# A change to a kernel

A Trainium2 kernel in raw Bass. Each change is traced through the code before it is run; then its result is given, and at the end why.

## The inputs

From the reference program:

~~~python
kernel_name = 'mk_flamingo_gated_d1_seqx_r4_c88f54'
~~~

The reference program's inputs, by name, type and shape:

~~~text
x: float32 [32, 112, 256]
ctx_1024: float32 [32, 375, 256]
g_xattn: float32 [1]
g_ffn: float32 [1]
L0_xattn_Wq: float32 [256, 256]
L0_xattn_bq: float32 [256]
L0_xattn_Wk: float32 [256, 256]
L0_xattn_bk: float32 [256]
L0_xattn_Wv: float32 [256, 256]
L0_xattn_bv: float32 [256]
L0_xattn_Wo: float32 [256, 256]
L0_xattn_bo: float32 [256]
L0_xattn_w1: float32 [64, 3]
L0_xattn_b1: float32 [64]
L0_xattn_w2: float32 [64, 64]
L0_xattn_b2: float32 [64]
L0_xattn_w3: float32 [1, 64]
L0_xattn_b3: float32 [1]
L0_ffn_w_gate: float32 [1024, 256]
L0_ffn_w_up: float32 [1024, 256]
L0_ffn_w_down: float32 [256, 1024]
~~~

## The kernel

This version passes the check below. Parts that the changes do not touch are left out, as marked.

~~~python
import math
from contextlib import ExitStack
import concourse.bass as bass
from concourse import mybir
F32 = mybir.dt.float32
BF16 = mybir.dt.bfloat16
ALU = mybir.AluOpType
ACT = mybir.ActivationFunctionType
AX = mybir.AxisListType
B, SQ, SK, D = 32, 112, 375, 256
H, DK = 16, 16
P = 128
C = D // P
HG = P // DK
KC = 3
KR = P
KEYS = [min(KR, SK - c * KR) for c in range(KC)]
SKP = KC * KR
VW = 32
F = 1024
FC = F // P
DH = 64
LOG_T_MIN, LOG_T_MAX = math.log(0.1), math.log(10.0)
EPS = 1e-5
ROUND = 1.5 * 2.0 ** 23
FLT_MAX = 3.4028234663852886e38
TWO_ONES = 1.0 + 0x3F80 / 2.0 ** 23
PARTS = 3
K_STACK = [0, 1, 2, 0, 1, 0]
STACK = len(K_STACK) * DK
MROW = STACK
SLOTS = 8
RING = 4
KRING = 6
CRING = 6
VRING = 3
SRING = 8
K_AHEAD = 2
Q_AHEAD = 2
V_LAG = 2
BACK = 26
O_LAG = 4
P_LAG = 5
LN_GROUPS = [(0, 1), (1, 4), (4, 10)]
HOMED = 4
LN2 = math.log(2.0)
TILES = B * SQ // P
GROUP = 2
EARLY_TILES = 22
EARLY_GROUPS = EARLY_TILES // GROUP
TAILED = EARLY_GROUPS + 1
HRING, XRING, X_LAG, T_LAG, Y_LAG, YRING = 4, 8, 2, 3, 6, 4
HHRING = 4
ON_DVE = 7
XSC_MIN = 1e-5 * math.sqrt(EPS)
GROUPS = TILES // GROUP
TAIL = SLOTS * B + 2
def gated_block(nc, x_d, ctx_d, cst, out_d):
    qbounce = nc.dram_tensor("qbounce", (KRING, PARTS, DK * H, SQ), BF16).ap()
    x2_d = nc.dram_tensor("x2_dram", (B, SQ, D), F32).ap()
# ... lines 61 to 63 left out
    with es:
        def sb(name, shape, dt=F32):
            return es.enter_context(nc.sbuf_tensor(name, shape, dt))
        def ps(name, shape, dt=F32):
            return es.enter_context(nc.psum_tensor(name, shape, dt))
        def sem(name):
            return es.enter_context(nc.semaphore(name))
# ... lines 71 to 81 left out
        ctxt = sb("ctxt", [P, CRING, C, SK])
        xn, xnt = sb("xn", [SQ, D]), sb("xnt", [P, C, SQ])
        kp, qp = sb("kp", [P, 2, C, PARTS, SK], BF16), sb("qp", [P, 2, PARTS, C, SQ], BF16)
        kf, qf = sb("kf", [P, C, SK]), sb("qf", [P, C, SQ])
# ... lines 86 to 103 left out
        rl, on, onn, ong = sb("rl", [SQ, H]), sb("on", [SQ, D]), sb("onn", [SQ, D]), sb("ong", [SQ, D])
        ot = sb("ot", [P, C, SQ])
        xa, xm, x2 = sb("xa", [SQ, 2, D]), sb("xm", [SQ, 2, D]), sb("x2", [SQ, 2, D])
        xt = sb("xt", [P, 2, D])
        LN_REST = LN_GROUPS[-1][1]
        PAIRS = (B - LN_REST) // 2
        x_in_pt = pt[0:SQ, :, :, :].rearrange("s a c q -> s (a c q)")
        passing = [x2[:, :, :], xt[0:SQ, :, :], xm[:, :, :]]
        def x_row(b):
            return x_in_pt[:, b * D:(b + 1) * D]
        FW = D * F // P
# ... lines 115 to 125 left out
        xl = ctxt[:, 2:4].rearrange("p i c k -> p (i c k)")[:, 0:2 * GROUP * D].rearrange("p (i g d) -> p i g d", i=2, g=GROUP)
        fxn = ex[:, :, :].rearrange("p a k -> p (a k)")[:, 0:2 * GROUP * D].rearrange("p (i g d) -> p i g d", i=2, g=GROUP)
        fxq = qp[:, :, :, :, :].rearrange("p i r c q -> p (i r c q)")[:, 0:2 * GROUP * D].rearrange("p (i g d) -> p i g d", i=2, g=GROUP)
        in_kp = kp[:, :, :, :, :].rearrange("p i c r k -> p (i c r k)")
        in_kf = kf.ap().bitcast(BF16).rearrange("p c k -> p (c k)")
        in_ctx = ctxt.ap().bitcast(BF16).rearrange("p i c k -> p i (c k)")[:, 4]
        room_at = [0]
        def roomy(ring, elements, bf16=False):
            first = room_at[0]
            each = elements // 2 if bf16 else elements
            room_at[0] = first + ring * each
            view = room.ap().bitcast(BF16) if bf16 else room.ap()
            scale = 2 if bf16 else 1
            return [view[:, scale * (first + i * each):scale * (first + (i + 1) * each)] for i in range(ring)]
        sg, hh = roomy(2, F), roomy(HHRING, F)
        hr = roomy(HRING, F)
        hq, hqt = roomy(HRING, F, True), roomy(HRING, F, True)
        ty, yo, xr = roomy(2, D), roomy(YRING, D), roomy(XRING, D)
        def in_half(h):
            return slice(h * FW // 2, (h + 1) * FW // 2)
        def halves(n):
            return [slice(0, F // 2), slice(F // 2, F)] if n == TILES - 1 else [slice(0, F)]
        def step_of(n):
            return n // GROUP if n < TILES - GROUP else n - (TILES - GROUP) // GROUP
        def in_step(j):
            return [n for n in range(TILES) if step_of(n) == j]
        def need(k):
            return (P * k + P - 1) // SQ
        def xqt(k):
            slot = k % (GROUP * TAILED)
            home, at = (in_kp, slot) if slot < 17 else (in_kf, slot - 17) if slot < EARLY_TILES else (in_ctx, slot - EARLY_TILES)
            return home[:, at * D:(at + 1) * D].rearrange("p (c r) -> p c r", c=C)
        p_s = [ps(f"p_s{i}", [P, 2, 512]) for i in range(2)]
        p_t = [ps(f"p_t{i}", [P, 512]) for i in range(2)]
        p_o = ps("p_o", [P, 512])
        p_m = ps("p_m", [P, 512])
        RIDE, RIDE_H, RIDE_G = SK, H // 4 * SQ, H // 4 * SQ + 2 * H
        ride = [p_s[i][:, :, RIDE:RIDE + SQ] for i in range(2)]
        o_acc = p_o[:, 0:H // 4 * SQ].rearrange("p (g q) -> p g q", q=SQ)
        t_m = p_o.ap().bitcast(BF16)[0:PARTS * H, 2 * RIDE_H:2 * RIDE_H + SQ]
        t_h1 = p_o[0:DH, RIDE_H:RIDE_H + 2 * H]
        t_h2 = p_o[0:DH, RIDE_G:RIDE_G + 2 * H]
        t_h3 = p_o[:, RIDE_H:RIDE_H + 2 * H]
        OT_AT = 2
        V_AT = {6: (0, V_LAG), 7: (1, V_LAG), 0: (2, V_LAG + 1)}
        V_COPY_AT = {7: (0, V_LAG), 0: (1, V_LAG + 1), 1: (2, V_LAG + 1)}
        last_ride = p_t[1][:, 0:C * SQ].rearrange("p (c q) -> p c q", c=C)
        tail_ride = p_s[0][:, 1, 0:C * SQ].rearrange("p (c q) -> p c q", c=C)
        zero = p_t[0][:, 511:512]
        p_g, p_u = p_s[0], p_s[1]
        p_y = [p_o, p_m]
        def st_home(r, i):
            return p_s[1][:, i, :] if r + BACK >= TAIL and r % 2 == 1 else p_t[i][:, :]
        def ride_of(t, m5):
            return last_ride if m5 == B - 1 else tail_ride if t >= TAIL else ride[t % 2]
        def p_xq(i):
            home = p_s[0].ap().bitcast(BF16).rearrange("p b k -> p (b k)") if i < EARLY_GROUPS else p_t[1].ap().bitcast(BF16)
            return home[:, 0:GROUP * D].rearrange("p (g c r) -> p g c r", g=GROUP, c=C)
        s_wk, s_wq, s_w = sem("s_k_weights"), sem("s_q_weights"), sem("s_weights")
        s_bk, s_k = sem("s_k_bias"), sem("s_ident")
        s_xs = [sem(f"s_x_rows{i}") for i in range(len(LN_GROUPS))]
        s_xp = [sem(f"s_x_pairs{i}") for i in range(len(passing))]
        s_pbn, s_pag = sem("s_pairs_bn"), sem("s_pairs_aggr")
        s_kd = sem("s_k0_split_chain")
        s_ones = sem("s_ones_rows")
        s_xa, s_xm = [sem(f"s_xa{i}") for i in range(2)], [sem(f"s_xm{i}") for i in range(2)]
        s_x2d = [sem(f"s_x2_in_dram{i}") for i in range(2)]
        s_ctx = [sem(f"s_ctx{i}") for i in range(CRING)]
        s_pre, s_ln, s_lnq = sem("s_setup_dve"), sem("s_ln_dve"), sem("s_ln_sqrt")
        s_prp, s_pra = sem("s_setup_pool"), sem("s_setup_act")
        s_xn, s_xt, s_xtc = sem("s_xn"), sem("s_xt"), sem("s_xt_copied")
        s_kmm, s_kc, s_kx, s_kp2 = (sem(f"s_k_{i}") for i in ("projected", "copied", "split_chain", "split"))
        s_qmm, s_qc, s_qs, s_qx, s_qp2 = (sem(f"s_q_{i}") for i in ("projected", "copied", "summed", "split_chain", "split"))
        s_vmm, s_vc = sem("s_v_projected"), sem("s_v_copied")
        s_kst = [sem(f"s_kstack{i}") for i in range(KRING)]
        s_qst = [sem(f"s_qstack{i}") for i in range(KRING)]
        s_qd = sem("s_q_in_dram")
        s_s, s_max, s_e1, s_bn = sem("s_scores"), sem("s_max"), sem("s_exp1"), sem("s_bn")
        s_mp, s_mpx, s_mt, s_mtc, s_mrow = sem("s_m_split"), sem("s_m_chain"), sem("s_m_transposed"), sem("s_m_copied"), sem("s_m_rows")
        s_feat, s_fx, s_fr = sem("s_feats"), sem("s_feat_chain"), sem("s_feat_recip")
        s_h1, s_g1, s_h2, s_g2, s_h3, s_lt, s_ltx, s_c = (sem(f"s_mlp_{i}") for i in ("h1", "g1", "h2", "g2", "h3", "logt", "clip", "c"))
        s_st, s_e2, s_pv, s_oc = sem("s_scores_t"), sem("s_exp2"), sem("s_pv"), sem("s_o_copied")
        s_ob, s_rl, s_on, s_onx, s_ong = (sem(f"s_o_{i}") for i in ("back", "recip", "normed", "guard_chain", "guarded"))
        s_ott, s_otc, s_op, s_xb, s_x2 = sem("s_ot"), sem("s_ot_copied"), sem("s_o_projected"), sem("s_xb"), sem("s_x2")
        s_wl = [sem(f"s_f_weights{i}") for i in range(3)]
        s_gfl, s_abs, s_tot, s_tn, s_scl, s_fw = (sem(f"s_f_{i}") for i in (
            "gate_loaded", "abs_sums", "total", "totals_chain", "scaled", "levels"))
        s_xl2 = [sem(f"s_f_stat_tile{i}") for i in range(2)]
        s_sc0, s_raw, s_raw2, s_smallw = sem("s_f_scaled_by_pool"), sem("s_f_unclipped"), sem("s_f_unclipped_by_pool"), sem("s_setup_weights")
        s_zero = sem("s_zero_column")
        s_bn2, s_ln2, s_sq2 = sem("s_f_bn"), sem("s_f_ln"), sem("s_f_sqrt")
        s_gl = [sem(f"s_f_x_group{i}") for i in range(2)]
        s_ag, s_gx, s_gr, s_gq, s_gt, s_gc, s_gs = (sem(f"s_f_x_{i}") for i in ("means", "chain", "rounded", "quant", "transposed", "copied", "scales"))
        s_g, s_u, s_sg, s_h, s_hmx, s_hsc, s_hinv, s_hr, s_hq = (sem(f"s_f_{i}") for i in (
            "gated", "up", "silu", "h", "hmax", "hscale", "hinverse", "hround", "hquant"))
        s_ht = [sem(f"s_f_ht{i}") for i in range(HRING)]
        s_hd = sem("s_f_last_clip")
        s_y, s_ysc, s_yc, s_yo = (sem(f"s_f_{i}") for i in ("down", "yscale", "y_scaled", "y"))
        s_xr = [sem(f"s_f_residual{i}") for i in range(XRING)]
        s_out = [sem(f"s_f_out{i}") for i in range(YRING)]
        WEIGHTS = 11
        PRP_ONES, PRP_ROWS, PRP_LN2, PRP_VA = 1, 3, 4, 4 + VRING
        WQ, IDB, TGBO, W1B = 2, 3, 1, 4
        WRAW_AT, ABS_AT, TOT_AT, VA_AT = (6, 1, 3), ((13, 14), (9, 10), (11, 12)), 15, (20, 25, 26)
        SCALE_AT, UNCLIPPED_AT, CLIP_ROWS = ((17, 19), (16, 17), (20, 21)), ((25, 26), (18, 19), (24, 24)), 6
        PAIR_AT, PAIR_BN, PAIR_AGGR, ROWS_AT = 2, 10, 11, 9
        TN_TOT, TN_SCALE, TN_TGD = 2, 3, 4
        LN_DONE = 4 * len(LN_GROUPS)
        LN_VPE, LN_ALL = LN_DONE + 1, LN_DONE + 2
        LN_AT, LN_SQRT_AT, LN_RSTD_AT = (None, -16, -6), (None, -13, -4), (None, None, -4)
        FIRST_STACK, X2_AT = -10, -8
        REST_VAR, REST_SQRT, REST_RSTD = 6 * SLOTS + 6, 6 * SLOTS + 7, 7 * SLOTS + 1
        def ln_group(x):
            return next(i for i, (first, end) in enumerate(LN_GROUPS) if first <= x < end)
        def pair_at(t, lag):
            j, off = divmod(t - PAIR_AT - lag, 3)
            return j if off == 0 and 0 <= j < PAIRS else None
        def count(per_batch, n, extra=0):
            return per_batch * n + extra
        def ring_count(per_use, n, ring):
            return per_use * (n // ring + 1)
        ORDER = ["V2", "Q", "K0", "OP", "K1", "OB", "V0", "V1"]
        OF = {"Q": Q_AHEAD, "V0": -V_LAG, "V1": -V_LAG, "V2": -V_LAG - 1, "OP": -P_LAG, "K0": K_AHEAD, "K1": K_AHEAD, "OB": -O_LAG}
        FIRST, FIRST_KEYS = 2, {-16: (0, 0), -14: (0, 1), -12: (1, 0), -10: (1, 1)}
        def k_home(f, c):
            return p_t[c] if f < FIRST else p_m
        def active(piece, n):
            return 0 <= n + OF[piece] < B
        def emptied(piece, n):
            b = n + OF[piece]
            return {
                "Q": (s_qc, count(1, b, 1)),
                "V0": (s_vc, count(3, b, 1)), "V1": (s_vc, count(3, b, 2)), "V2": (s_vc, count(3, b, 3)),
                "K0": (s_kc, count(2, b, 1)), "K1": (s_kc, count(2, b, 2)),
                "OB": (s_on, count(1, b, 1)), "OP": (s_x2, count(1, b, 1)),
            }[piece]
        def before(piece, n):
            at = ORDER.index(piece)
            while n >= -K_AHEAD:
                at -= 1
                if at < 0:
                    n, at = n - 1, SLOTS - 1
                if n >= -K_AHEAD and active(ORDER[at], n) and not (ORDER[at] in ("K0", "K1") and n + K_AHEAD < FIRST):
                    return emptied(ORDER[at], n)
            return None
        def exps_done(t, i):
            return 2 * t + i + 1
        def pair_of(n):
            return n % 2 == 0 and 2 <= n <= B
        def roomy_row(n):
            return pair_of(n) and n < B
        def queries_at(n):
            return 0 if roomy_row(n - 1) else 1
        def turned(t):
            n, p = divmod(t, SLOTS)
            x = n + 1 + Q_AHEAD if p == 7 and pair_of(n) else n + Q_AHEAD if p == 0 and not pair_of(n - 1) else B
            return x if 0 <= x < B else None
        BETWEEN = {SLOTS * (B + 3) + 4: 0, SLOTS * (B + 3) + 6: 1, SLOTS * (B + 3) + 7: 2, SLOTS * (B + 4) + 1: 3, SLOTS * (B + 4) + 2: 4, SLOTS * (B + 4) + 5: 5, SLOTS * (B + 5) + 4: 6, SLOTS * (B + 6) + 4: 7}
        X_AT, SQ_AT = TAIL, 9
        VAR_AT, SQRT_AT, RSTD_AT, RSTD_LATE = SLOTS * B + 6, SLOTS * B + 7, SLOTS * (B + 3) + 2, 18
        IDLE = {TILES: 2, TILES + 3: 1}
        LATE_AT = {10: TAILED, 13: TAILED + 1}
        def stat_slot(b):
            n = b + P_LAG + 2
            return SLOTS * n + 5 if n > B - 2 else SLOTS * (n + n % 2) + 7
        def stat_load_slot(b):
            return SLOTS * (b + P_LAG + 1) + 6 if b + P_LAG + 2 > B - 2 else SLOTS * (b + P_LAG + 2)
        def group_at(t, lag):
            i, odd = divmod(t - X_AT - lag, 2)
            return i if odd == 0 and 0 <= i < TAILED else None
        def timeline(slot, tile):
            for t in range(-SLOTS * K_AHEAD, SLOTS * (B + P_LAG + 1) + 7):
                slot(t)
                if t in BETWEEN:
                    tile(BETWEEN[t])
            for s in range(len(BETWEEN), TILES + Y_LAG + 3):
                tile(s)
        block = es.enter_context(nc.Block())
        @block.sync
        def _(sp):
            def load_ctx(b):
                sp.dma_start(ctxt[:, b % CRING], ctx_d[b].rearrange("(c p) k -> p c k", p=P)).then_inc(s_ctx[b % CRING], 16)
            def load_xa(b):
                sp.dma_start(xa[:, b % 2, :], x_d[b]).then_inc(s_xa[b % 2], 16)
            def load_w(dst, name, done):
                sp.dma_start(dst[:, :, :], cst[name].rearrange("(c p) o -> p c o", p=P)).then_inc(done, 16)
            def load_x(i):
                first, end = LN_GROUPS[i]
                sp.dma_start(x_in_pt[:, first * D:end * D].rearrange("s (b d) -> s b d", d=D), x_d[first:end].rearrange("b s d -> s b d")).then_inc(s_xs[i], 16)
            load_x(0)
            load_ctx(0)
            sp.dma_start(ident[:, :], cst["ident"]).then_inc(s_k, 16)
            load_x(1)
            load_ctx(1)
            load_x(2)
            load_ctx(2)
            def load_pair(j):
                if j >= len(passing):
                    sp.wait_ge(s_pbn, count(1, j - len(passing), 1))
                b = LN_REST + 2 * j
                sp.dma_start(passing[j % len(passing)], x_d[b:b + 2].rearrange("b s d -> s b d")).then_inc(s_xp[j % len(passing)], 16)
            def stack_first():
                for i, part in sorted(enumerate(K_STACK), key=lambda s: s[1]):
                    if i == part:
                        sp.wait_ge(*((s_kx, 1), (s_kx, 3), (s_kp2, 1))[part])
                    if i == 1:
                        bounce_q(0)
                    dst = kst[0][i * DK:(i + 1) * DK].rearrange("d (h c) k -> d h c k", c=C)[:, :, 0, 0:SK]
                    sp.dma_start(dst, kp[:, 0, 0, part, :]).then_inc(s_kst[0], 16)
            def stack_k(f, c):
                sp.wait_ge(s_kp2, count(2, f, c + 1))
                for i, part in enumerate(K_STACK):
                    dst = kst[f % KRING][i * DK:(i + 1) * DK].rearrange("d (h c) k -> d h c k", c=C)[:, :, c, 0:SK]
                    sp.dma_start(dst, kp[:, f % 2, c, part, :]).then_inc(s_kst[f % KRING], 16)
            def bounce_q(f):
                sp.wait_ge(s_qp2, count(1, f, 1))
                sp.dma_start(qbounce[f % KRING].rearrange("r (p c) q -> p r (c q)", c=C),
                             qp[:, f % 2].rearrange("p r c q -> p r (c q)")).then_inc(s_qd, 16)
            def load_group(i):
                if i >= 2:
                    sp.wait_ge(s_gx, count(4, i - 2, 1))
                for g in range(GROUP):
                    k = GROUP * i + g
                    sp.dma_start(xl[:, i % 2, g, :], x2_rows[P * k:P * (k + 1)]).then_inc(s_gl[i % 2], 16)
            def slot(t):
# ... lines 351 to 365 left out
                if p == 5 and 0 <= n - 4 < B:
# ... lines 367 to 371 left out
                    sp.dma_start(xm[:, m % 2, :], x_d[m]).then_inc(s_xm[m % 2], 16)
                if p == 5 and 0 <= n - P_LAG < B:
                    m5 = n - P_LAG
                    sp.wait_ge(s_x2, count(1, m5, 1))
                    sp.dma_start(x2_d[m5], x2[:, m5 % 2, :]).then_inc(s_x2d[m5 % 2], 16)
                if t == FIRST_STACK:
                    stack_first()
# ... lines 379 to 390 left out
                j = pair_at(t, 0)
                if j is not None:
                    load_pair(j)
                if 1 <= t - ROWS_AT + 1 < KRING:
# ... lines 395 to 405 left out
                i = group_at(t, -3)
                if i is not None:
                    if i == 0:
                        sp.wait_ge(s_vmm, count(3, 27, 3))
# ... lines 410 to 436 left out
        def _(pool):
# ... lines 438 to 475 left out
            def slot(t):
                n, p = divmod(t, SLOTS)
                m, m5 = n - O_LAG, n - P_LAG
                if p == 0 and 0 <= n - 1 < B:
                    b = n - 1
# ... lines 481 to 490 left out
                    nc.gpsimd.tensor_tensor(nmp[:, 2], nmr[:, :], nmp[:, 1], ALU.subtract).then_inc(s_mp, 1)
                if p == 1 and pair_of(n - 1):
                    j = (n - 1) // 2
                    pool.wait_ge(s_lt, j)
# ... lines 495 to 497 left out
                if p == 6 and 0 < n + K_AHEAD < B:
                    split_k(n + K_AHEAD, 1)
                if p == 1 and 0 <= m5 < B:
                    if m5 == 0:
                        pool.wait_ge(s_smallw, TGBO)
                    else:
                        pool.wait_ge(s_x2, count(1, m5))
                    pool.wait_ge(s_xm[m5 % 2], ring_count(16, m5, 2))
                    nc.gpsimd.tensor_tensor(xm[:, m5 % 2, :], xm[:, m5 % 2, :], bo[0:SQ, :], ALU.add).then_inc(s_xb, 1)
                if p == 3 and 0 < n + Q_AHEAD < B:
                    split_q(n + Q_AHEAD)
                if p == 2 and pair_of(n):
                    j, r0, t0 = n // 2, (n - 2) % RING, (n - 2) % SRING
                    sv = stats[:, r0:r0 + 2].rearrange("q b h s -> q (b h) s")
                    me, ve, mo, vo = sv[:, :, 1], sv[:, :, 2], sv[:, :, 4], sv[:, :, 5]
                    def upto(i):
                        pool.wait_ge(s_fx, 9 * (j - 1) + i)
# ... lines 515 to 533 left out
                    nc.gpsimd.tensor_tensor(fc[:, :], fc[:, :], fe[:, :], ALU.add).then_inc(s_fx, 1)
                if p == 4 and pair_of(n):
                    j = n // 2
                    pool.wait_ge(s_fr, j)
# ... lines 538 to 541 left out
                if (p == 5 and n >= 0 or t == X2_AT) and 1 < n + 3 < B:
                    x = n + 3
                    pool.wait_ge(s_ln, LN_ALL if x >= LN_REST else 4 * ln_group(x) + 4)
                    pool.wait_ge(s_xt, count(1, x))
                    if x >= HOMED:
                        pool.wait_ge(s_xa[x % 2], ring_count(16, x - HOMED, 2))
# ... lines 548 to 550 left out
                if p == 7 and 0 <= m < B:
# ... lines 552 to 554 left out
                    if m > 0:
                        pool.wait_ge(s_ott, count(1, m))
                    pool.wait_ge(s_onx, count(2, m, 2))
                    nc.gpsimd.tensor_tensor(ong[:, :], onn[:, :], on[:, :], ALU.add).then_inc(s_ong, 1)
# ... lines 559 to 584 left out
                i = group_at(t, 2)
                if i is not None:
                    quant_group(i)
            def quant_group(i):
                pool.wait_ge(s_gr, count(1, i, 1))
                if i == 0:
                    pool.wait_ge(s_qd, 16 * B)
                if i >= 2:
                    pool.wait_ge(s_gt, count(1, i - 2, 1))
                nc.gpsimd.tensor_scalar(fxq[:, i % 2], fxn[:, i % 2], 1.0, -ROUND, ALU.mult, ALU.add).then_inc(s_gq, 1)
# ... lines 595 to 620 left out
        def _(dve):
            steps = [0]
            def chain(ins, done, at):
                steps[0] += 1
                ins.then_inc(done, 1)
                dve.wait_ge(done, at)
            def ln_stats(i):
                first, end = LN_GROUPS[i]
                dve.wait_ge(s_xs[i], 16)
                for b in range(first, end):
                    last = nc.vector.bn_stats(st1[:, b], x_row(b))
                chain(last, s_ln, count(4, i, 1))
                for b in range(first, end):
                    last = nc.vector.bn_aggr(mv[:, b], st1[:, b])
                chain(last, s_ln, count(4, i, 2))
                chain(nc.vector.tensor_scalar(vpe[0:SQ, first:end], mv[:, first:end, 1], EPS, None, ALU.add), s_ln, count(4, i, 3))
            def ln_rstd(i):
                first, end = LN_GROUPS[i]
                dve.wait_ge(s_lnq, i + 1)
                chain(nc.vector.reciprocal(rstd[:, first:end], sdev[0:SQ, first:end]), s_ln, count(4, i, 4))
# ... lines 641 to 643 left out
            dve.wait_ge(s_wq, 32)
            chain(nc.vector.tensor_scalar(wq[:, :, :], wq[:, :, :], 0.25, None, ALU.mult), s_pre, 1)
            chain(nc.vector.tensor_scalar(bq[:, :], bq[:, :], 0.25, None, ALU.mult), s_pre, WQ)
            def split_first_q():
                lo, mid, hi = (qp[:, 0, i] for i in range(PARTS))
                chain(nc.vector.tensor_copy(hi, qf[:, :, :]), s_qx, 1)
                dve.wait_ge(s_qs, 1)
                chain(nc.vector.tensor_tensor(qf[:, :, :], qf[:, :, :], hi, ALU.subtract), s_qx, 2)
                chain(nc.vector.tensor_copy(mid, qf[:, :, :]), s_qx, 3)
                nc.vector.tensor_tensor(lo, qf[:, :, :], mid, ALU.subtract).then_inc(s_qp2, 1)
            def split_first_k():
                hi, mid, lo = (kp[:, 0, 1, i] for i in range(PARTS))
                dve.wait_ge(s_kc, 2)
                chain(nc.vector.tensor_copy(hi, kf[:, 1]), s_kd, 1)
                chain(nc.vector.tensor_tensor(kf[:, 1], kf[:, 1], hi, ALU.subtract), s_kd, 2)
                chain(nc.vector.tensor_copy(mid, kf[:, 1]), s_kd, 3)
                dve.wait_ge(s_kp2, 1)
                nc.vector.tensor_tensor(lo, kf[:, 1], mid, ALU.subtract).then_inc(s_kp2, 1)
            def setup(t):
# ... lines 663 to 667 left out
                if t == -14:
                    split_first_q()
                    split_first_k()
                    ln_rstd(1)
                    dve.wait_ge(s_xt, 1)
                    nc.vector.tensor_scalar(xn[:, :], x_row(1), mv[:, 1, 0:1], rstd[:, 1:2], ALU.subtract, ALU.mult).then_inc(s_xn, 1)
                if t == -6:
                    dve.wait_ge(s_k, 16)
                    chain(nc.vector.tensor_copy(identb[:, :], ident[:, :]), s_pre, IDB)
                j = pair_at(t, PAIR_BN - PAIR_AT)
                if j is not None:
                    b = LN_REST + 2 * j
                    dve.wait_ge(s_xp[j % len(passing)], ring_count(16, j, len(passing)))
# ... lines 681 to 683 left out
                j = pair_at(t, PAIR_AGGR - PAIR_AT)
                if j is not None:
                    b = LN_REST + 2 * j
                    dve.wait_ge(s_pbn, count(1, j, 1))
# ... lines 688 to 690 left out
                if t == REST_VAR:
                    dve.wait_ge(s_pag, PAIRS)
                    nc.vector.tensor_scalar(vpe[0:SQ, LN_REST:B], mv[:, LN_REST:B, 1], EPS, None, ALU.add).then_inc(s_ln, 1)
                if t == REST_RSTD:
                    dve.wait_ge(s_lnq, len(LN_GROUPS) + 1)
                    nc.vector.reciprocal(rstd[:, LN_REST:B], sdev[0:SQ, LN_REST:B]).then_inc(s_ln, 1)
            def slot(t):
                n, p = divmod(t, SLOTS)
                m, m5 = n - O_LAG, n - P_LAG
                def copy_v(b, ch):
                    if ch == 0 and b < VRING:
                        dve.wait_ge(s_prp, PRP_LN2 + b + 1)
                    if ch == 0 and b >= VRING:
                        dve.wait_ge(s_pv, count(4, b - VRING, 4))
                    dve.wait_ge(s_vmm, count(3, b, ch + 1))
                    nc.vector.tensor_tensor(va[b % VRING][0:KEYS[ch], ch, :, 0:DK], p_m[0:KEYS[ch], 0:D].rearrange("k (h d) -> k h d", d=DK),
                                            bv[0:KEYS[ch], :].rearrange("k (h d) -> k h d", d=DK), ALU.add).then_inc(s_vc, 1)
                if p in V_COPY_AT:
                    ch, lag = V_COPY_AT[p]
                    if roomy_row(n - 1) and p in (0, 1):
                        if p == 0:
                            copy_v(n - lag, 2)
                    elif 0 <= n - lag < B:
                        copy_v(n - lag, ch)
                if p == queries_at(n) + 1 and 0 <= n + Q_AHEAD < B:
                    b = n + Q_AHEAD
                    dve.wait_ge(s_qmm, count(1, b, 1))
                    if b > 0:
                        dve.wait_ge(s_qp2, count(1, b))
                    nc.vector.tensor_tensor(qf[:, :, :], p_m[:, 0:C * SQ].rearrange("p (c q) -> p c q", c=C),
                                            bq[:, :].unsqueeze(2).to_broadcast([P, C, SQ]), ALU.add).then_inc(s_qc, 1)
                    dve.wait_ge(s_qc, count(1, b, 1))
                    nc.vector.tensor_reduce(sumq[:, b % SRING, :], qf[:, :, :], axis=AX.X, op=ALU.add).then_inc(s_qs, 1)
                if p == 4 and 0 <= m5 < B:
                    dve.wait_ge(s_op, count(1, m5, 1))
                    dve.wait_ge(s_xb, count(1, m5, 1))
                    if m5 >= 2:
                        dve.wait_ge(s_x2d[m5 % 2], ring_count(16, m5 - 2, 2))
                    nc.vector.scalar_tensor_tensor(out=x2[:, m5 % 2, :], in0=p_m[0:SQ, 0:D], scalar=tg[0:SQ, 0:1], in1=xm[:, m5 % 2, :],
                                                   op0=ALU.mult, op1=ALU.add).then_inc(s_x2, 1)
                if p == 6 and 0 <= m < B:
                    ob = p_m[0:SQ, 0:H * VW].rearrange("q (h v) -> q h v", v=VW)
                    dve.wait_ge(s_ob, count(1, m, 1))
                    nc.vector.reciprocal(rl[:, :], ob[:, :, DK]).then_inc(s_rl, 1)
                    dve.wait_ge(s_rl, count(1, m, 1))
                    if m > 0:
                        dve.wait_ge(s_ong, count(1, m))
                    nc.vector.tensor_tensor(on[:, :].rearrange("q (h d) -> q h d", d=DK), ob[:, :, 0:DK],
                                            rl[:, :].unsqueeze(2).to_broadcast([SQ, H, DK]), ALU.mult).then_inc(s_on, 1)
                if p == 4 and pair_of(n):
                    j = n // 2
                    dve.wait_ge(s_fx, 9 * (j - 1) + 3)
                    nc.vector.reciprocal(fa[:, :], fa[:, :]).then_inc(s_fr, 1)
                if 0 <= t - 2 < SLOTS * B:
                    nb, pb = divmod(t - 2, SLOTS)
                    for i in range(2):
                        dve.wait_ge(s_e1, exps_done(t - 2, i))
                        last = nc.vector.bn_stats(stats[:, nb % RING, 2 * pb + i], ex[0:SQ, 2 * (t % 2) + i, :])
                    last.then_inc(s_bn, 1)
                if 0 <= t < SLOTS * B:
                    dve.wait_ge(s_s, count(SLOTS, n, p + 1))
                if p == OT_AT and 0 <= m5 < B:
                    dve.wait_ge(s_ott, count(1, m5, 1))
                    if m5 > 0:
                        dve.wait_ge(s_op, count(1, m5))
                    nc.vector.tensor_copy(ot[:, :, :], ride_of(t, m5)).then_inc(s_otc, 1)
                x = turned(t)
                if x is not None:
                    dve.wait_ge(s_xt, count(1, x, 1))
                    if x > 0:
                        dve.wait_ge(s_qmm, count(1, x))
                    nc.vector.tensor_copy(xnt[:, :, :], ride[t % 2]).then_inc(s_xtc, 1)
                if 0 <= t < SLOTS * B:
                    nc.vector.tensor_reduce(nm[:, n % RING, 2 * p:2 * p + 2], p_s[t % 2][0:SQ, :, 0:SK], axis=AX.X, op=ALU.max,
                                            negate=True).then_inc(s_max, 1)
                now = [k for k in range(TILES) if t == stat_slot(need(k))]
                for k in now:
                    dve.wait_ge(s_xl2[k % 2], ring_count(16, k, 2))
                    nc.vector.bn_stats(st2[:, k, :], xt[:, k % 2, :]).then_inc(s_bn2, 1)
                if p == 7 and roomy_row(n):
                    copy_v(n - V_LAG, 1)
                for k in now:
                    dve.wait_ge(s_bn2, k + 1)
                    nc.vector.bn_aggr(mv2[:, k], st2[:, k]).then_inc(s_ag, 1)
                setup(t)
                if t == TOT_AT:
                    dve.wait_ge(s_tot, 1)
                    nc.vector.tensor_scalar(wtot[:, :], p_t[0][:, 0:3], 1.0 / (D * F), None, ALU.mult).then_inc(s_tn, 1)
                    dve.wait_ge(s_tn, 1)
                    nc.vector.tensor_scalar(wtot[:, :], wtot[:, :], 1e-5, None, ALU.max).then_inc(s_tn, 1)
                    dve.wait_ge(s_tn, TN_TOT)
                    nc.vector.reciprocal(wscale[:, :], wtot[:, :]).then_inc(s_tn, 1)
                    dve.wait_ge(s_pra, 2)
                    nc.vector.tensor_tensor(tgd[:, :], tgf[:, :], wtot[:, 2:3], ALU.mult).then_inc(s_tn, 1)
                i = group_at(t, 0)
                if i is not None:
                    x_group(i)
                i = group_at(t, 4)
                if i is not None:
                    copy_group(i)
                if t == VAR_AT:
                    rows_var(0, EARLY_TILES, 0)
                if t == RSTD_AT:
                    rows_scale(0, EARLY_TILES, 0)
            def rows_var(first, end, j):
                dve.wait_ge(s_ag, end)
                nc.vector.tensor_scalar(vpe2[:, first:end], mv2[:, first:end, 1], EPS, None, ALU.add).then_inc(s_ln2, 1)
            def rows_scale(first, end, j):
                dve.wait_ge(s_sq2, j + 1)
                nc.vector.reciprocal(rstd2[:, first:end], sdev2[:, first:end]).then_inc(s_ln2, 1)
                dve.wait_ge(s_ln2, count(3, j, 2))
                dve.wait_ge(s_gx, count(4, end // GROUP))
                nc.vector.tensor_tensor(rstd2[:, first:end], rstd2[:, first:end], xsc[:, first:end], ALU.mult).then_inc(s_ln2, 1)
                dve.wait_ge(s_ln2, count(3, j, 3))
                nc.vector.tensor_scalar(gsc[:, first:end], rstd2[:, first:end], wtot[:, 0:1], None, ALU.mult).then_inc(s_gs, 1)
                nc.vector.tensor_scalar(usc[:, first:end], rstd2[:, first:end], wtot[:, 1:2], None, ALU.mult).then_inc(s_gs, 1)
            def x_group(i):
                of = slice(GROUP * i, GROUP * (i + 1))
# ... lines 809 to 818 left out
                for g in range(GROUP):
                    k = GROUP * i + g
                    if i < TAILED:
                        last = nc.vector.tensor_scalar(fxn[:, i % 2, g], xl[:, i % 2, g], mv2[:, k, 0:1], None, ALU.subtract)
                    else:
                        last = nc.vector.scalar_tensor_tensor(out=fxn[:, i % 2, g], in0=xl[:, i % 2, g], scalar=mv2[:, k, 0:1],
# ... lines 825 to 891 left out
        def _(act):
            def load_w(dst, name, done):
                act.dma_start(dst[:, :, :], cst[name].rearrange("(c p) o -> p c o", p=P)).then_inc(done, 16)
            def load(dst, name, done):
                act.dma_start(dst[:, :], cst[name]).then_inc(done, 16)
            def root(first, end):
                nc.scalar.activation(sdev[0:SQ, first:end], vpe[0:SQ, first:end], ACT.Sqrt).then_inc(s_lnq, 1)
            def stack_first():
                act.wait_ge(s_prp, PRP_ONES + 1)
                for i, part in sorted(enumerate(K_STACK), key=lambda s: s[1]):
                    if i == part:
                        act.wait_ge(*((s_kd, 1), (s_kd, 3), (s_kp2, 2))[part])
                    dst = kst[0][i * DK:(i + 1) * DK].rearrange("d (h c) k -> d h c k", c=C)[:, :, 1, 0:SK]
                    act.dma_start(dst, kp[:, 0, 1, part, :]).then_inc(s_kst[0], 16)
# ... lines 906 to 913 left out
            def slot(t):
# ... lines 915 to 941 left out
                def copy_k():
                    c = (p - 3) // 2
                    if f == 0 and c == 0:
                        act.wait_ge(s_bk, 16)
                    act.wait_ge(s_kmm, count(2, f, c + 1))
                    if f > 0:
                        act.wait_ge(s_kp2, count(2, f - 1, c + 1))
                    nc.scalar.activation(kf[:, c], k_home(f, c)[:, 0:SK], ACT.Identity, bias=bk[:, c:c + 1],
                                         accum_out=sumk[:, f % SRING, c:c + 1]).then_inc(s_kc, 1)
                copying = p in (3, 5) and 0 <= f < B
                if copying and not 0 < t < BACK:
                    copy_k()
                for i in range(1, len(LN_GROUPS)):
                    if t == LN_SQRT_AT[i]:
                        act.wait_ge(s_ln, count(4, i, 3))
                        root(*LN_GROUPS[i])
                if p == 7 and pair_of(n):
                    act.wait_ge(s_h2, n // 2)
                    if n > 2:
# ... lines 961 to 964 left out
                    root(LN_REST, B)
                if t == SQRT_AT:
                    act.wait_ge(s_ln2, 1)
                    nc.scalar.activation(sdev2[:, 0:EARLY_TILES], vpe2[:, 0:EARLY_TILES], ACT.Sqrt).then_inc(s_sq2, 1)
                if p == 0 and pair_of(n - 1):
                    act.wait_ge(s_h3, (n - 1) // 2)
                    if n > 3:
                        act.wait_ge(s_ltx, (n - 1) // 2 - 1)
                    nc.scalar.activation(lt[:, :], t_h3, ACT.Identity, bias=b3[:, 0:1]).then_inc(s_lt, 1)
                if p == 2 and pair_of(n - 1):
                    if n == 3:
                        act.wait_ge(s_prp, PRP_LN2)
                    act.wait_ge(s_ltx, (n - 1) // 2)
                    r0 = (n - 3) % RING
                    nc.scalar.activation(ct[:, r0:r0 + 2].rearrange("p b h -> p (b h)"), ltc[:, :], ACT.Exp, scale=-1.0, bias=ln2[:, 0:1]).then_inc(s_c, 1)
                if p == 2 and 0 <= n - 1 < B:
                    b = n - 1
                    act.wait_ge(s_mt, count(1, b, 1))
                    if b > 0:
                        act.wait_ge(s_mrow, count(16, b))
                    nc.scalar.copy(nmt[:, :], t_m).then_inc(s_mtc, 1)
                if p == 4 and 0 <= m < B:
                    act.wait_ge(s_pv, count(4, m, 4))
                    if m > 0:
                        act.wait_ge(s_ob, count(1, m))
                    nc.scalar.copy(oa[:, :, :], o_acc).then_inc(s_oc, 1)
                r = t - BACK - 1
                if 0 <= r < SLOTS * B:
                    nr, pr = divmod(r, SLOTS)
                    if r % 2 == 0 and r >= 4:
                        act.wait_ge(s_pv, count(4, nr, pr // 2 - 1))
                    for i in range(2):
                        h = 2 * pr + i
                        act.wait_ge(s_st, count(2 * SLOTS, nr, h + 1))
                        if h == 0 and nr % 2 == 0:
                            act.wait_ge(s_c, nr // 2 + 1)
                        if r == 0 and i == 0:
                            act.wait_ge(s_raw, 5)
                        nc.scalar.activation(pt[:, (2 * r + i) % 8], st_home(r, i)[:, 0:KC * SQ].rearrange("k (c q) -> k c q", c=KC), ACT.Exp,
                                             scale=ct[:, nr % RING, h:h + 1]).then_inc(s_e2, 1)
                if 0 <= t - 1 < SLOTS * B:
                    ne, pe_ = divmod(t - 1, SLOTS)
                    act.wait_ge(s_max, count(SLOTS, ne, pe_ + 1))
                    if t - 1 >= 2:
                        act.wait_ge(s_bn, count(SLOTS, ne, pe_ - 1))
                    for i in range(2):
                        h = 2 * pe_ + i
                        nc.scalar.activation(ex[0:SQ, 2 * ((t - 1) % 2) + i, :], p_s[(t - 1) % 2][0:SQ, i, 0:SK], ACT.Exp,
                                             bias=nm[:, ne % RING, h:h + 1]).then_inc(s_e1, 1)
                if copying and 0 < t < BACK:
                    copy_k()
                for i in (1, 2, 0):
                    for h in range(2):
                        half = in_half(h)
                        if t == ABS_AT[i][h]:
                            act.wait_ge(s_wl[i], 16)
                            nc.scalar.activation(wq8[i][:, half], wraw[i][:, half], ACT.Abs, accum_out=wsum[:, h, i:i + 1]).then_inc(s_abs, 1)
                        if t == SCALE_AT[i][h] and i > 0:
                            act.wait_ge(s_tn, TN_SCALE)
                            nc.scalar.activation(wraw[i][:, half], wraw[i][:, half], ACT.Copy, scale=wscale[:, i:i + 1], bias=ROUND).then_inc(s_scl, 1)
                        if t == UNCLIPPED_AT[i][h] and (i, h) != (2, 1):
                            if i == 0:
                                act.wait_ge(s_sc0, 2)
                            else:
                                act.wait_ge(s_scl, 2 * i)
                            act.wait_ge(s_abs, 6)
                            nc.scalar.activation(wq8[i][:, half], wraw[i][:, half], ACT.Copy, bias=-ROUND).then_inc(s_raw, 1)
                if p == 6 and pair_of(n):
                    act.wait_ge(s_h1, n // 2)
                    if n == 2:
                        act.wait_ge(s_w, 16 * WEIGHTS)
                    if n > 2:
                        act.wait_ge(s_h2, n // 2 - 1)
                    nc.scalar.activation(hid1[:, :], t_h1, ACT.Gelu, bias=b1[:, 0:1]).then_inc(s_g1, 1)
                i = group_at(t, 1)
                if i is not None:
                    round_group(i)
            def round_group(i):
                act.wait_ge(s_gx, count(4, i, 4))
                for g in range(GROUP):
                    k = GROUP * i + g
                    last = nc.scalar.activation(fxn[:, i % 2, g], fxn[:, i % 2, g], ACT.Copy, scale=xinv[:, k:k + 1], bias=ROUND)
                last.then_inc(s_gr, 1)
            def tile(s):
                n = s - Y_LAG - 1
                if 0 <= n < TILES - ON_DVE:
                    act.wait_ge(s_y, count(1, n, 1))
# ... lines 1052 to 1076 left out
        def _(pe):
# ... lines 1078 to 1080 left out
            def take(piece, n):
                free = before(piece, n)
                if free is not None:
                    pe.wait_ge(*free)
            def first_key(f, c):
                if f == 0 and c == 0:
                    pe.wait_ge(s_wk, 16)
                if c == 0:
                    pe.wait_ge(s_ctx[f], 16)
                if f > 0:
                    pe.wait_ge(s_kc, count(2, f - 1, c + 1))
                for k in range(C):
                    last = nc.tensor.matmul(p_t[c][:, 0:SK], wk[:, k, c * P:(c + 1) * P], ctxt[:, f, k, :], start=(k == 0), stop=(k == C - 1))
                last.then_inc(s_kmm, 1)
            def slot(t):
                n, p = divmod(t, SLOTS)
                m, m5, f = n - O_LAG, n - P_LAG, n + K_AHEAD
                mm = nc.tensor.matmul
                if t >= SLOTS * B:
                    pe.wait_ge(s_e1, exps_done(min(t - 2, SLOTS * B - 1), 1))
                back, x = p == OT_AT and 0 <= m5 < B, turned(t)
                if back:
                    pe.wait_ge(s_ong, count(1, m5, 1))
                    if m5 == B - 1:
                        pe.wait_ge(s_e2, 2 * SLOTS * B)
                        pe.wait_ge(s_gc, TAILED)
                if x is not None:
                    if x == 0:
                        pe.wait_ge(s_k, 16)
                    else:
                        pe.wait_ge(s_xtc, count(1, x))
                    pe.wait_ge(s_xn, count(1, x, 1))
                if 0 <= t < SLOTS * B and p == 0:
                    pe.wait_ge(s_kst[n % KRING], ring_count(192, n, KRING))
                    pe.wait_ge(s_qst[n % KRING], ring_count(48, n, KRING))
                for i in range(2):
# ... lines 1117 to 1119 left out
                    if back:
                        turn = nc.tensor.transpose(ride_of(t, m5)[:, i, :], ong[:, i * P:(i + 1) * P], ident[0:SQ, 0:SQ])
                        if last:
                            turn.then_inc(s_ott, 1)
                    if x is not None:
                        turn = nc.tensor.transpose(ride[t % 2][:, i, :], xn[:, i * P:(i + 1) * P], ident[0:SQ, 0:SQ])
                        if last:
                            turn.then_inc(s_xt, 1)
                    if 0 <= t < SLOTS * B:
                        h = 2 * p + i
                        scores = mm(p_s[t % 2][0:SQ, i, 0:SK], qst[n % KRING][0:STACK, h, :], kst[n % KRING][0:STACK, h, 0:SK], start=True, stop=True)
                        if last:
                            scores.then_inc(s_s, 1)
                if x is not None and t in FIRST_KEYS:
                    first_key(*FIRST_KEYS[t])
                r = t - BACK
# ... lines 1136 to 1149 left out
                def scores_t():
# ... lines 1151 to 1157 left out
                    for i in range(2):
                        h = 2 * pr + i
                        same = r - 1 if t <= TAIL else r - 2
                        if t == TAIL + 1:
                            pe.wait_ge(s_e1, 2 * SLOTS * B)
                        elif r > 0:
# ... lines 1164 to 1167 left out
                weighted = 0 <= g < SLOTS * B and g % 2 == 1
                if 0 <= r < SLOTS * B and t >= TAIL:
                    scores_t()
                if p == 1 and pair_of(n - 1):
                    pe.wait_ge(s_lt, (n - 1) // 2)
                if p == 3 and 0 <= n - 1 < B:
# ... lines 1174 to 1176 left out
                if p == 1 and 0 <= n - 1 < B:
# ... lines 1178 to 1182 left out
                    nc.tensor.transpose(t_m, nmp[:, :, :].rearrange("q r h -> q (r h)"), identb[0:SQ, 0:SQ]).then_inc(s_mt, 1)
                if p == 7 and pair_of(n):
                    pe.wait_ge(s_g1, n // 2)
                    mm(t_h2, w2t[:, :], hid1[:, :], start=True, stop=True).then_inc(s_h2, 1)
                if p == queries_at(n) and active("Q", n):
                    take("Q", n)
                    if n + Q_AHEAD == 0:
                        pe.wait_ge(s_pre, WQ)
                    pe.wait_ge(s_xtc, count(1, n + Q_AHEAD, 1))
                    for c in range(C):
                        for k in range(C):
                            last = mm(p_m[:, c * SQ:(c + 1) * SQ], wq[:, k, c * P:(c + 1) * P], xnt[:, k, :], start=(k == 0), stop=(k == C - 1))
                    last.then_inc(s_qmm, 1)
                def value(ch, v, row):
                    take(f"V{ch}", row)
                    if v == 0 and ch == 0:
                        pe.wait_ge(s_w, 16 * WEIGHTS)
                    for k in range(C):
                        last = mm(p_m[0:KEYS[ch], 0:D], ctxt[:, v % CRING, k, ch * KR:ch * KR + KEYS[ch]], wv[:, k, :], start=(k == 0), stop=(k == C - 1))
                    last.then_inc(s_vmm, 1)
                if p in V_AT and active(f"V{V_AT[p][0]}", n) and not (p == 0 and roomy_row(n - 1)):
                    value(V_AT[p][0], n - V_AT[p][1], n)
                if p == 3 and active("OP", n):
                    take("OP", n)
                    pe.wait_ge(s_otc, count(1, m5, 1))
                    for k in range(C):
                        last = mm(p_m[0:SQ, 0:D], ot[:, k, :], wo[:, k, :], start=(k == 0), stop=(k == C - 1))
                    last.then_inc(s_op, 1)
                if t in FIRST_KEYS and p != 0:
                    first_key(*FIRST_KEYS[t])
# ... lines 1213 to 1220 left out
                if p == 5 and active("OB", n):
# ... lines 1222 to 1225 left out
                    last.then_inc(s_ob, 1)
                if p == 5 and pair_of(n):
                    j = n // 2
                    if j == 1:
# ... lines 1230 to 1239 left out
                if weighted and p == 7:
                    if pair_of(n):
                        pe.wait_ge(s_g2, n // 2)
                    pv()
                if p == 7 and pair_of(n):
                    if roomy_row(n):
                        value(2, n + 1 - V_AT[0][1], n + 1)
                    pe.wait_ge(s_g2, n // 2)
                    mm(t_h3, w3b[:, :], hid2[:, :], start=True, stop=True).then_inc(s_h3, 1)
                if 0 <= r < SLOTS * B and t < TAIL:
                    scores_t()
                if t == TOT_AT:
# ... lines 1252 to 1255 left out
                i = group_at(t, 3)
                if i is not None:
                    if i == 0:
                        pe.wait_ge(s_e1, 2 * SLOTS * B)
# ... lines 1260 to 1262 left out
            def transpose_group(i):
                pe.wait_ge(s_gq, count(1, i, 1))
                if i > 0:
                    pe.wait_ge(s_gc, count(1, i))
                for g in range(GROUP):
                    for c in range(C):
                        last = nc.tensor.transpose(p_xq(i)[:, g, c, :], fxq[:, i % 2, g, c * P:(c + 1) * P], identb[:, :])
                last.then_inc(s_gt, 1)
            def product(dst, wm, n):
                for hf in range(2):
                    for k in range(C):
                        last = nc.tensor.matmul(dst[:, hf, :], xqt(n)[:, k, :], wq8[wm][:, k * F + hf * 512:k * F + (hf + 1) * 512],
                                                start=(k == 0), stop=(k == C - 1))
                return last
            def tile(s):
                n = s
                if 0 <= n < TILES:
                    pe.wait_ge(s_gc, count(1, n // GROUP, 1))
                    if n == 0:
                        pe.wait_ge(s_gc, EARLY_GROUPS)
                        pe.wait_ge(s_otc, B - 1)
                        pe.wait_ge(s_fw, 6)
                    else:
# ... lines 1286 to 1311 left out
                if s - 4 in LATE_AT:
                    if LATE_AT[s - 4] == TAILED:
                        pe.wait_ge(s_otc, B)
                    transpose_group(LATE_AT[s - 4])
            timeline(slot, tile)
def kernel(x, ctx_1024, g_xattn, g_ffn, L0_xattn_Wq, L0_xattn_bq, L0_xattn_Wk, L0_xattn_bk, L0_xattn_Wv, L0_xattn_bv,
# ... lines 1318 to 1322 left out
    def rows(a, n=P):
        a = np.asarray(a).reshape(-1)
        return np.broadcast_to(a, (n, a.size))
    def by_tile(w):
        w = np.asarray(w)
        return w.reshape(HG, C, DK, -1).transpose(1, 2, 0, 3).reshape(D, -1)
    arrays = {
# ... lines 1330 to 1339 left out
        "ident": np.eye(P, dtype=np.float32), "hmask": np.tile(np.eye(HG, dtype=np.float32), (DK, 1)),
# ... lines 1341 to 1343 left out
    aps = {k[:-5]: nc.dram_tensor(k, a.shape, mybir.dt.from_np(a.dtype), kind="ExternalInput").ap() for k, a in arrays.items()}
    out = nc.dram_tensor("out_dram", (B, SQ, D), F32, kind="ExternalOutput").ap()
# ... lines 1346 to 1348 left out
~~~

## The check

Each version is built for the chip and then run in the instruction-level simulator with its race detector on. The run must end, and the outputs must be finite and agree with the reference within bounds. A version can fail by a data race, a semaphore race, a deadlock, NaN or inf, wrong values, a read of memory that it has not written, or a refusal by the build. The simulator fills memory that was never written with NaN and refuses most reads of bytes that still belong to an earlier tile.

## Change 1, to the kernel above

~~~diff
--- before.py
+++ after.py
@@ -166,7 +166,7 @@
         t_h1 = p_o[0:DH, RIDE_H:RIDE_H + 2 * H]
         t_h2 = p_o[0:DH, RIDE_G:RIDE_G + 2 * H]
         t_h3 = p_o[:, RIDE_H:RIDE_H + 2 * H]
-        OT_AT = 2
+        OT_AT = 1
         V_AT = {6: (0, V_LAG), 7: (1, V_LAG), 0: (2, V_LAG + 1)}
         V_COPY_AT = {7: (0, V_LAG), 0: (1, V_LAG + 1), 1: (2, V_LAG + 1)}
         last_ride = p_t[1][:, 0:C * SQ].rearrange("p (c q) -> p c q", c=C)
@@ -177,7 +177,7 @@
         def st_home(r, i):
             return p_s[1][:, i, :] if r + BACK >= TAIL and r % 2 == 1 else p_t[i][:, :]
         def ride_of(t, m5):
-            return last_ride if m5 == B - 1 else tail_ride if t >= TAIL else ride[t % 2]
+            return last_ride if m5 == B - 1 else tail_ride if t >= SLOTS * B else ride[t % 2]
         def p_xq(i):
             home = p_s[0].ap().bitcast(BF16).rearrange("p b k -> p (b k)") if i < EARLY_GROUPS else p_t[1].ap().bitcast(BF16)
             return home[:, 0:GROUP * D].rearrange("p (g c r) -> p g c r", g=GROUP, c=C)
@@ -275,10 +275,10 @@
         def roomy_row(n):
             return pair_of(n) and n < B
         def queries_at(n):
-            return 0 if roomy_row(n - 1) else 1
+            return 1
         def turned(t):
             n, p = divmod(t, SLOTS)
-            x = n + 1 + Q_AHEAD if p == 7 and pair_of(n) else n + Q_AHEAD if p == 0 and not pair_of(n - 1) else B
+            x = n + 1 + Q_AHEAD if p == 7 and n >= 0 else n + Q_AHEAD if p == 0 and n <= 0 else B
             return x if 0 <= x < B else None
         BETWEEN = {SLOTS * (B + 3) + 4: 0, SLOTS * (B + 3) + 6: 1, SLOTS * (B + 3) + 7: 2, SLOTS * (B + 4) + 1: 3, SLOTS * (B + 4) + 2: 4, SLOTS * (B + 4) + 5: 5, SLOTS * (B + 5) + 4: 6, SLOTS * (B + 6) + 4: 7}
         X_AT, SQ_AT = TAIL, 9
@@ -749,13 +749,13 @@
                     last.then_inc(s_bn, 1)
                 if 0 <= t < SLOTS * B:
                     dve.wait_ge(s_s, count(SLOTS, n, p + 1))
-                if p == OT_AT and 0 <= m5 < B:
+                if p == OT_AT and 0 <= m5 < B and t >= SLOTS * B:
                     dve.wait_ge(s_ott, count(1, m5, 1))
                     if m5 > 0:
                         dve.wait_ge(s_op, count(1, m5))
                     nc.vector.tensor_copy(ot[:, :, :], ride_of(t, m5)).then_inc(s_otc, 1)
                 x = turned(t)
-                if x is not None:
+                if x is not None and t < 0:
                     dve.wait_ge(s_xt, count(1, x, 1))
                     if x > 0:
                         dve.wait_ge(s_qmm, count(1, x))
@@ -1005,6 +1005,16 @@
                 if 0 <= t - 1 < SLOTS * B:
                     ne, pe_ = divmod(t - 1, SLOTS)
                     act.wait_ge(s_max, count(SLOTS, ne, pe_ + 1))
+                    x, m5 = turned(t - 1), ne - P_LAG
+                    if x is not None:
+                        act.wait_ge(s_xt, count(1, x, 1))
+                        act.wait_ge(s_qmm, count(1, x))
+                        nc.scalar.copy(xnt[:, :, :], ride[(t - 1) % 2]).then_inc(s_xtc, 1)
+                    if pe_ == OT_AT and 0 <= m5 < B:
+                        act.wait_ge(s_ott, count(1, m5, 1))
+                        if m5 > 0:
+                            act.wait_ge(s_op, count(1, m5))
+                        nc.scalar.copy(ot[:, :, :], ride_of(t - 1, m5)).then_inc(s_otc, 1)
                     if t - 1 >= 2:
                         act.wait_ge(s_bn, count(SLOTS, ne, pe_ - 1))
                     for i in range(2):
~~~

### Trace

1. The diff, hunk by hunk.
 - `OT_AT` goes from 2 to 1. The back transposes of `ong` move to p=1, and so does DVE's copy to `ot`.
 - `ride_of` chooses `tail_ride` (`p_s[0]` bank 1, columns 0:224) from t>=256 instead of t>=258.
 - `queries_at` is always 1. The Q matmuls run at p=1, and the DVE Q copy at p=2.
 - `turned` gives x=n+3 at p=7 for every n>=0, and x=n+2 at p=0 for n<=0.
 - DVE keeps the `ot` copy only for t>=256 and the `xnt` copy only for t<0.
 - ACT gains both copies in slot t for t-1 in 0..255. They touch `xnt`, `ot`, `ride`, `s_xt`, `s_qmm`, `s_xtc`, `s_ott`, `s_op`, `s_otc`.

2. Is every x covered exactly once? t=-16 gives x=0 and t=-8 gives x=1, both copied by DVE. t=0 gives x=2 (ACT, slot 1), t=7 gives x=3 (ACT, slot 8), t=15 gives x=4. The last is n=28, t=231, x=31. All 32 are taken in order, so `s_xtc` reaches 32.

3. Is `xn` ready for the earlier transposes? x=3 moves from t=8 to t=7. Pool writes `xn` for x=n+3 at p=5 (t=5) after `s_xt`>=x, and x=2 was transposed at t=0. PE waits `s_xn`>=x+1. For x=10, now t=63, Pool waits `LN_ALL` at t=61, and DVE supplies it at `REST_RSTD`=57. The chain points backward in slots.

4. Is every m5 covered once in `ot`? t=8(m5+5)+1. m5=0 is t=41 and m5=26 is t=249, copied in ACT slots 42 and 250. m5=27 is t=257, and m5=31 is t=289, both DVE. t=257 fails ACT's `t - 1 < 256` test when `t-1`=257, so nothing is copied twice.

5. Do two engines incrementing one semaphore race? For `s_xtc`, ACT's first increment (x=2) follows `s_xt`>=3. PE reached that transpose only after `s_xtc`>=2, so DVE's increments precede it. For `s_otc`, DVE's m5=27 waits `s_op`>=27, and PE issued that projection only after `s_otc`>=27. Both handovers are ordered, and the same edges cover the write-after-write on `xnt` and `ot`.

6. Can `xnt` or `ot` be overwritten while PE reads? ACT waits `s_qmm`>=x, meaning the projections through x-1 are finished. It also waits `s_op`>=m5 when m5>0. These are the waits DVE used to carry. For x=2, `s_qmm`>=2 is met by rows -2 and -1.

7. Bank conflicts on `p_s`. ACT in slot t reads `ride[(t-1)%2]`, both banks of `p_s[(t-1)%2]`, cols 375:487. It has first waited `s_max` for t-1, so DVE's reduction of these banks is complete. DVE in slot t reduces the other pair. PE writes the pair again in slot t+1. The wait per i there lies in left-out lines 1117 to 1119; the intended bound is the exps of t-1. ACT issues its ride copy before these exps, and the Trainium skill's PSUM page gives ScalarE a strict FIFO queue, so the exp's completion increment follows the copy. The old exps already needed that protection for the same banks.

8. Reuse of `ride[1]` by both purposes: x at 8n-1, then `ong` at 8n+1. ACT empties the first in slot 8n, ahead of the exps of slot 8n-1. The second is two slots later, under the bound of step 7. For t=0, `ride[0]` is emptied in slot 1 and the next `p_s[0]` write is in slot 2.

9. Tail home at t=257. The old choice at m5=27 was t=258 with `tail_ride`; with the old threshold t=257 would have used `ride[1]`. Now `p_s[0]` bank 1 is written. Its last scores are slot 254, and PE waits at t=257 for `exps_done(255,1)`=512, all exps. `st_home` uses `p_s[1]` only from TAIL. `p_xq` for early groups spans 512 bf16, 1024 bytes, in bank 0 of `p_s[0]`, from t=261. No overlap with bank 1.

10. Later tail uses: m5=28, 29, 30 at t=265, 273, 281. Before each, PE's OP for the previous m5 waited `s_otc`. Tile 0 (t=284) writes `p_g = p_s[0]` after `s_otc`>=31, so m5=30 at 281 is already copied. m5=31 at t=289 uses `p_t[1]` after `s_e2`>=512 (last exp in ACT slot 282) and `s_gc`>=12 (group 11: transposed 283, copied 284). Late groups wait `s_otc`>=B. DVE's copy at 289 now precedes tile 3 rather than following it; PE also transposes before tile 3, so the two agree.

11. Does the earlier `ong` deadlock? PE slot 8n+1 waits `s_ong`>=m5+1, produced by Pool at p=7 of the previous row, slot 8n-1. That needs `s_on` from DVE slot 8n-2, which needs `s_ob` from PE slot 8n-3. Pool's `s_ott`>=m concerns the previous transpose. At the end: Pool 287, DVE 286, PE 285, all before 289. No cycle shows.

12. Does ACT deadlock with Q? PE slot 8n+1 waits `s_xtc` for x=n+2 from ACT slot 8n. That slot needs `s_max` of 8n-1, `s_st` of PE slot 8n-1, `s_h3` of 8n-1, and `s_qmm` from row n-1. For n=0, PE slot 1 waits for ACT slot 1, which needs DVE slot 0 and PE's slot-0 transpose. In slot 1 PE issues scores before Q, and nothing in ACT slot 1 needs PE's Q. For `ot`, PE slot 8n+3 waits ACT slot 8n+2, whose needs include PE slot 8n+1 (`s_ott`, `s_mt`, `s_st`), DVE's `s_max` of slot 8n+1 and Pool's `s_ltx`. These point backward.

13. Moved Q in odd rows: does `p_m` order hold? With roomy n-1, V2 is issued at the end of p=7 and copied by DVE at p=0. Q at p=1 takes V2's `s_vc`, is copied at p=2, and `ORDER` then has K0. Even rows already follow Q at 1, copy at 2. K0 placement and `split_q`'s body are left out, but `split_q` is called at p=3, after the p=2 copy. `sumq` slot b%8 replaces batch n-6, whose pair was consumed rows ago.

14. Operand legality: `nc.scalar.copy` from fp32 PSUM `[128, 2, 112]` to fp32 SBUF. ScalarE may read PSUM, and the kernel's `oa` copy has the same kind. Values are only copied, so the arithmetic is unchanged.

15. Weighing: no printed line shows a fault. The riskiest new access is ACT's read of `ride[(t-1)%2]` between DVE's reduction and PE's rewriting. `act.wait_ge(s_max, ...)` closes one side, and the exps following the copy with `s_e1` close the other. Left-out lines 1117 to 1119 and possible aliases remain unseen. The forecast is that this version will pass.

Verdict before the run: it passes the check (chance of passing: 86 in 100).

### Result

The version passed the check. It also gave the right result on a Trainium2 chip.

## Why change 1 passed

A near version failed with a data race:

~~~text
PsumBankConflict: PSUM bank conflict (core 0): PE WRITE(p_s1) and the earlier DVE READ(p_s1) both use PSUM bank 2, partitions 0-31, and nothing orders them: the earlier instruction is DVE instruction #1154 and engine PE is only synchronized with DVE instructions through #1148.
Prior Instruction I-6017 : DVE TensorCopy wait:S[s_o_projected]>=27 out=[dt.float32@ot_set:[[224, 128], [1, 224]]] in=[dt.float32@p_s1_set+375:[[1024, 128], [512, 2], [1, 112]]]  update:S[s_ot_copied]++1
[cut]
~~~

From that version to this one:

~~~diff
--- before.py
+++ after.py
@@ -178,5 +178,5 @@
             return p_s[1][:, i, :] if r + BACK >= TAIL and r % 2 == 1 else p_t[i][:, :]
         def ride_of(t, m5):
-            return last_ride if m5 == B - 1 else tail_ride if t >= TAIL else ride[t % 2]
+            return last_ride if m5 == B - 1 else tail_ride if t >= SLOTS * B else ride[t % 2]
         def p_xq(i):
             home = p_s[0].ap().bitcast(BF16).rearrange("p b k -> p (b k)") if i < EARLY_GROUPS else p_t[1].ap().bitcast(BF16)
~~~

The weak spot is batch 27's turn. With `OT_AT = 1` it falls at t = 8·32+1 = 257, below `TAIL` = 258. The kernel before the change did it at 258, where `t >= TAIL` already chose `tail_ride`. The near version kept that test, so DVE copied `ride[1]` out of `p_s1`; the message's `s_o_projected>=27` and offset 375 identify this copy.

The PE write is not named. Likely it is `scores_t` at t=259: r=233 is odd, so `st_home` returns `p_s[1][:, i, :]`, bank 2 for i=0. PE's wait there, `pe.wait_ge(s_e1, 2 * SLOTS * B)`, covers ACT's exps but not this DVE copy. Its wait on `s_otc` for the `OP` piece comes later in the same slot, because `scores_t()` is issued earlier once t >= TAIL.

`tail_ride if t >= SLOTS * B` moves the turn to `p_s[0]` bank 1. PE has waited for `exps_done(255, 1)` = 512 first. Early `p_xq` groups stay in bank 0, and tile 0 writes `p_g` only after `s_otc` reaches 31.

For 0 <= t < 256 the ride is read by ACT before the exps whose `s_e1` PE waits for; for t < 0 DVE still copies it. The deciding rule, which the message applies by bank and partitions and the Trainium skill's PSUM page states, is that two engines must be ordered on one bank and quadrant even at different columns.

The trace in hindsight. The forecast was right. Step 9 decided it: it placed batch 27 at t=257, noted that the old threshold "would have used `ride[1]`", and closed `p_s[0]` bank 1 with the wait for 512 exps; step 10 closed the later tail. It did not follow what `ride[1]` would have met, the odd `st_home` writes from 259, which the near version's run likely shows. Step 15 ranked the ACT ride read as riskier than this. Step 7 left the per-bank wait in left-out lines open, and step 13 left `split_q` and K0 placement open; the pass settles these for the simulator, and the chip run gave the right result.

To carry over. When a PSUM read is moved to an earlier slot near a phase change, recompute which bank the slot-dependent home function returns at the first tail slot, and find the wait by which the bank's next writer is ordered after that particular reading engine.
